# A change to a kernel

A Trainium2 kernel in raw Bass for eight cores. Each change is traced through the code before it is run; then its result is given, and at the end why.

## The inputs

From the reference program:

~~~python
kernel_name = 'mk_prb_d1_jaxref_1024_2764e6'
~~~

The reference program's inputs, by name, type and shape, before any split over the cores:

~~~text
L0_attn_x: float32 [8, 4096, 1024]
L0_attn_W_in: float32 [4192, 1024]
L0_attn_W_dt: float32 [2048, 64]
L0_attn_b_dt: float32 [2048]
L0_attn_A_log: float32 [2048, 16]
L0_attn_D: float32 [2048]
L0_attn_conv_w: float32 [2048, 1, 4]
L0_attn_conv_b: float32 [2048]
L0_attn_W_out: float32 [1024, 2048]
L0_attn_ln_g: float32 [1024]
L0_attn_ln_b: float32 [1024]
L0_ffn_CB: float32 [1024, 1024]
L0_ffn_SCB: float32 [1024]
L0_ffn_bias: float32 [1024]
~~~

## The kernel

This version passes the check below. Parts that the changes do not touch are left out, as marked.

~~~python
import math
import numpy as np
from contextlib import ExitStack
import concourse.bass as bass
import concourse.mybir as mybir
from concourse.bass_utils import run_bass_kernel_spmd
F32 = mybir.dt.float32
F32R = mybir.dt.float32r
BF16 = mybir.dt.bfloat16
AF = mybir.ActivationFunctionType
ALU = mybir.AluOpType
L, D, DI, NS, RK = 4096, 1024, 2048, 16, 64
NJ = DI // 128
NK = D // 128
T = 1024
NW = L // T
NTB = T // 128
NSTEP = NW * NJ
NG = NSTEP * NS
NB = NG // 4
NH = 4
LAG = 3
EPS = 1e-5
def build_nc():
    nc = bass.Bass("TRN2", target_bir_lowering=False)
    def din(name, shape):
        return nc.dram_tensor(name, shape, F32, kind="ExternalInput").ap()
    def dscr(name, shape, dtype):
        return nc.dram_tensor(name, shape, dtype, kind="Internal").ap()
# ... lines 30 to 42 left out
    out = nc.dram_tensor("out", [L, D], F32, kind="ExternalOutput").ap()
    h_WoU = dscr("h_WoU", [12, 128, 4 * 512], BF16)
    h_xnT = dscr("h_xnT", [128, NK, L], BF16)
    h_yg = dscr("h_yg", [128, NJ, L], BF16)
    h_Wx = dscr("h_Wx", [NJ, 128, NK * 128], BF16)
    h_Wz = dscr("h_Wz", [NJ, 128, NK * 128], BF16)
    h_dt = dscr("h_dt", [NW, 128, T], BF16)
    stk = ExitStack()
    ent = stk.enter_context
    with stk:
        def sem(name):
            return ent(nc.semaphore(name))
        def sb(name, shape, dtype):
            return ent(nc.sbuf_tensor(name, shape, dtype))
        pX, pY, pXS, pCV, pDT, pLN, pZ, pOU, pT = [sem(n) for n in (
            "pX", "pY", "pXS", "pCV", "pDT", "pLN", "pZ", "pOU", "pT")]
        aC, aE, aXS, aU, aDT, aZ, aYS, aOA, aOB, aST, aRS, aSM, aS2, aR2, aSQ, aV, aFR = [sem(n) for n in (
            "aC", "aE", "aXS", "aU", "aDT", "aZ", "aYS", "aOA", "aOB", "aST", "aRS", "aSM", "aS2", "aR2", "aSQ", "aV", "aFR")]
        vC, vS, vK, vTI, vXN, vBD, vR, vT2, vO = [sem(n) for n in (
            "vC", "vS", "vK", "vTI", "vXN", "vBD", "vR", "vT2", "vO")]
        gK, gHU, gDT, gDTU, gYG, gBD, gTI, gXN, gR, gT2, gO, gSEQ, gXB, gFF, gLN, gDD, gCD = [sem(n) for n in (
            "gK", "gHU", "gDT", "gDTU", "gYG", "gBD", "gTI", "gXN", "gR", "gT2", "gO", "gSEQ", "gXB", "gFF", "gLN", "gDD", "gCD")]
        qC, qCW, qWS, qXW, qXL, qLN, qWx, qWz = [sem(n) for n in (
            "qC", "qCW", "qWS", "qXW", "qXL", "qLN", "qWx", "qWz")]
        qWxs, qWzs, qWxl, qWzl, qDS, qDL = [sem(n) for n in ("qWxs", "qWzs", "qWxl", "qWzl", "qDS", "qDL")]
        qX1 = [sem("qX1a"), sem("qX1b"), sem("qX1c")]
        qT = [sem("qTa"), sem("qTb")]
        qXS = [sem("qXSa"), sem("qXSb")]
        qH = [sem("qHa"), sem("qHb"), sem("qHc"), sem("qHd")]
        qYS = [sem("qYSa"), sem("qYSb")]
        qDT = [sem("qDTa"), sem("qDTb")]
        qWO = [sem("qWO" + c) for c in "abcdef"]
# ... lines 75 to 83 left out
        identb = sb("identb", [128, 128], BF16)
# ... lines 85 to 88 left out
        Wpre = sb("Wpre", [128, NK, 160], BF16)
# ... lines 90 to 97 left out
        st1 = sb("st1", [128, NW * NTB, 4], F32)
        dtp = sb("dtp", [128, T], BF16)
        dte = sb("dte", [128, 128], BF16)
        CB = [sb("CB_a", [128, NTB, 2 * NS], BF16), sb("CB_b", [128, NTB, 2 * NS], BF16)]
        BD = sb("BD", [128, NS, NTB, 128], BF16)
        CD = sb("CD", [128, NS, NTB, 128], BF16)
        xs = sb("xs", [128, T + 4], F32R)
        hist = sb("hist", [128, NJ, 3], F32R)
        kdiag = sb("kdiag", [128, 4, 128], F32R)
# ... lines 107 to 110 left out
        dtuT = [sb("dtuT_a", [128, NTB, 128], BF16), sb("dtuT_b", [128, NTB, 128], BF16)]
        sz = [sb("sz_a", [128, T], BF16), sb("sz_b", [128, T], BF16)]
        dA = [sb("dA_" + c, [128, T], F32) for c in "abc"]
        hb = sb("hb", [128, NH, T], BF16)
        hT = [sb("hT_" + c, [128, NTB, 128], BF16) for c in "abcd"]
        carry = sb("carry", [128, NJ * NS], F32)
        ysb = sb("ysb", [128, T], F32)
        ygt = sb("ygt", [128, NJ, 128], BF16)
        xnt = sb("xnt", [128, NK, 128], BF16)
        xres = sb("xres", [128, D], F32)
        rr = sb("rr", [128, D], F32)
        ff = sb("ff", [128, D], F32)
        st2 = sb("st2", [128, 8], F32)
        pXt = [ent(nc.psum_tensor("pX_a", [128, T], F32)), ent(nc.psum_tensor("pX_b", [128, T], F32))]
        pYt = ent(nc.psum_tensor("pY_t", [128, T], F32))
        pM = ent(nc.psum_tensor("pM_t", [128, T], F32))
        M0, M1 = pM[:, 0:512], pM[:, 512:1024]
        block = ent(nc.Block())
        def ln1_step(s):
            if 2 <= s < 2 + NTB:
                return NTB + s - 2
            w, jj = divmod(s + 1, NJ)
            return (w + 1) * NTB + jj // 2 if 1 <= w < NW - 1 and jj % 2 == 0 else None
        def lnsmall_step(s):
            return ln1_step(s - 1)
        def o_step(s):
            return s - NJ if NJ <= s < NSTEP else None
        def ln2_step(s):
            q = o_step(s - 1)
            return q // 2 if q is not None and q % 2 == 1 else None
        def first_phase(s):
            if (s + 1) % NJ == 0:
                return ("x", s + 1) if s + 1 < NSTEP else (None, None)
            return "z", s
        def later_phase(s):
            if s % NJ == NJ - 2:
                return "z", s + 1
            return ("x", s + 2) if s + 2 < NSTEP else (None, None)
        NOQ = (NW - 1) * NJ
        NOT = NOQ // 2
        def tok(i):
            return slice(i * 128, (i + 1) * 128)
        def xin_of(i):
            return (ff, xres)[i % 2] if i < NTB else ff
        def xn_of(i):
            return (xn, sz[0])[i % 2] if i < NTB else xn
        def x1_wait(eng, i):
            if i < NTB:
                eng.wait_ge(qX1[i % 2], 16 * (i // 2 + 1))
            else:
                eng.wait_ge(qX1[2], 16 * (i - NTB + 1))
        def T_wait(eng, i):
            if i < NTB:
                eng.wait_ge(qT[i % 2], 16 * (i // 2 + 1))
            else:
                eng.wait_ge(qT[0], 16 * (NTB // 2 + i - NTB + 1))
        def yt_wait(eng, i):
            if i < NOT:
                eng.wait_ge(qYT[0], 16 * (i + 1))
            else:
                k = i - NOT
                eng.wait_ge(qYT[k % 2], 16 * ((NOT if k % 2 == 0 else 0) + k // 2 + 1))
        def x2_wait(eng, i):
            if i < NOT:
                eng.wait_ge(qX2[0], 16 * (i + 1))
            else:
                k = i - NOT
                eng.wait_ge(qX2[k % 2], 16 * ((NOT if k % 2 == 0 else 0) + k // 2 + 1))
        def wo_units(q):
            e = q % 2
            return [6 * e + r for r in range(6)] if q // 2 % 2 == 0 else [11 - 6 * e - r for r in range(6)]
        def o_half(q):
            return wo_units(q)[0] // 6
        def ff_first(q):
            return q // 2 % 2 == 0
# ... lines 186 to 202 left out
        def wo_tail(u):
            if u < 6:
                return wo[wo_slot[u]][:]
            k = u - 6
            return BD[:].rearrange("p a b c -> p (a b c)")[:, k * 2048:(k + 1) * 2048].rearrange("p (k o) -> p k o", o=512)
        @block.sync
        def _(sync):
# ... lines 210 to 217 left out
            for i in range(NTB):
                sync.wait_ge(vXN, i + 1)
                sync.dma_start_transpose(out=xnT[:, :, tok(i)], in_=xn_of(i)[:]).then_inc(qT[i % 2], 16)
                if i + 2 < NTB:
                    sync.dma_start(out=xin_of(i)[:], in_=x[tok(i + 2), :]).then_inc(qX1[i % 2], 16)
                T_wait(sync, i)
                sync.dma_start(out=h_xnT[:, :, tok(i)], in_=xnT[:, :, tok(i)]).then_inc(qXS[0], 16)
            def wo_load(l):
                if l >= len(wo_loads):
                    return
                unit, slot, use = wo_loads[l]
                if use is None:
                    sync.wait_ge(qWS, 16 * 12)
                else:
                    sync.wait_ge(pOU, use + 1)
                src = h_WoU[unit].rearrange("p (k o) -> p k o", o=512)
                sync.dma_start(out=wo[slot][:], in_=src).then_inc(qWO[slot], 16)
            def turn_h(g):
                sync.wait_ge(vS, g + 1)
                if g >= NH:
                    sync.wait_ge(pY, g - NH + 1)
                sync.dma_start_transpose(out=hT[g % NH][:], in_=hb[:, g % NH, :]).then_inc(qH[g % NH], 16)
            def wx_keep(p):
                if p < NJ:
                    sync.wait_ge(qWx, 16 * (p + 1))
                    sync.dma_start(out=h_Wx[p].rearrange("p (k c) -> p k c", c=128), in_=wx[:]).then_inc(qWxs, 16)
            def wz_keep(p):
                if p < NJ:
                    sync.wait_ge(qWz, 16 * (p + 1))
                    sync.dma_start(out=h_Wz[p].rearrange("p (k c) -> p k c", c=128), in_=wz[:]).then_inc(qWzs, 16)
            def wx_load(p):
                if NJ <= p < NSTEP:
                    sync.wait_ge(qWxs, 16 * NJ)
                    sync.wait_ge(pXS, 2 * p)
                    sync.dma_start(out=wx[:], in_=h_Wx[p % NJ].rearrange("p (k c) -> p k c", c=128)).then_inc(qWxl, 16)
            def wz_load(p):
                if NJ <= p < NSTEP:
                    sync.wait_ge(qWzs, 16 * NJ)
                    sync.wait_ge(pZ, 2 * p)
                    sync.dma_start(out=wz[:], in_=h_Wz[p % NJ].rearrange("p (k c) -> p k c", c=128)).then_inc(qWzl, 16)
            for s in range(-1, NSTEP):
                w, j = divmod(s, NJ)
                p = s + 1
                i = ln1_step(s - 1)
# ... lines 262 to 264 left out
                if i is not None:
                    sync.wait_ge(gXN, i - NTB + 1)
                    if i > NTB:
                        sync.wait_ge(pLN, i)
                        sync.wait_ge(qXS[1], 16 * (i - NTB))
                    sync.dma_start_transpose(out=xnTt[:], in_=xn[:]).then_inc(qT[0], 16)
                if s == -1:
                    wx_keep(0)
                for n in range(NS):
                    if s >= 0:
                        turn_h(16 * s + n)
                    if q is not None and q % 2 == 0 and n in (13, 15):
                        wo_load(6 + 3 * q + (n - 13) // 2)
                    if q is not None and q % 2 == 1 and n in (1, 4, 6, 8):
                        wo_load(6 + 3 * (q - 1) + {1: 2, 4: 3, 6: 4, 8: 5}[n])
                    if s == NJ - 1 and n in (5, 7, 9, 11, 13, 15):
                        wo_load((n - 5) // 2)
                    if q is not None and q % 2 == 0 and n == (7 if j == 0 else 1):
                        t = q // 2
                        if t >= 1:
                            sync.wait_ge(pOU, 6 * q)
                        if t % NTB == 0:
                            for k in range(2):
# ... lines 288 to 320 left out
                    if n == 12 and j == NJ - 2 and s >= 0 and w + 1 < NW:
                        sync.wait_ge(pZ, 2 * s + 4)
                        sync.wait_ge(qXS[1], 16 * NTB * (w + 1))
                        sync.dma_start(out=xnT[:], in_=h_xnT[:, :, (w + 1) * T:(w + 2) * T]).then_inc(qXW, 16)
                    if n == 14 and ts is not None:
                        sync.wait_ge(aSM, ts + 1)
                        sync.dma_start(out=h_dt[ts // NTB][:, tok(ts % NTB)], in_=dte[:]).then_inc(qDS, 16)
            sync.wait_ge(pX, NG)
            for u in (8, 9, 10, 11, 6, 7):
                sync.dma_start(out=wo_tail(u), in_=h_WoU[u].rearrange("p (k o) -> p k o", o=512)).then_inc(qWT, 16)
            for k in range(2):
                sync.wait_ge(qYS[k], 16 * (NSTEP // 2))
            sync.wait_ge(pOU, 6 * NOQ)
            sync.dma_start(out=ygt_tail[0], in_=h_yg[:, :, tok(NOT)]).then_inc(qYT[0], 16)
            sync.wait_ge(pY, NG)
            sync.dma_start(out=ygt_tail[1], in_=h_yg[:, :, tok(NOT + 1)]).then_inc(qYT[1], 16)
            for k in range(NTB):
                i = NOT + k
                if k + 2 < NTB:
                    sync.wait_ge(pT, 2 * k + 1)
                    sync.dma_start(out=ygt_tail[k % 2], in_=h_yg[:, :, tok(i + 2)]).then_inc(qYT[k % 2], 16)
                sync.wait_ge(vO, k + 1)
                sync.dma_start(out=out[tok(i), :], in_=out_tail[k % 2][:]).then_inc(qO[k % 2], 16)
# ... lines 344 to 347 left out
        def _(tensor):
            tensor.wait_ge(qCW, 32)
            tensor.wait_ge(vC, 1)
            def ln_small(i):
                src = xnT[:, :, tok(i)] if i < NTB else xnTt[:]
                ps = (M0, M1)[i % 2] if i < NTB else M1
                T_wait(tensor, i)
                for k in range(NK):
                    tensor.matmul(ps[:, 0:128], Wpre[:, k, 0:128], src[:, k, :], start=(k == 0), stop=(k == NK - 1))
                for k in range(NK):
                    ins = tensor.matmul(ps[:, 128:160], src[:, k, :], Wpre[:, k, 128:160], start=(k == 0), stop=(k == NK - 1))
                ins.then_inc(pLN, 1)
            for i in range(NTB):
                if i >= 2:
                    tensor.wait_ge(aSM, i - 1)
                ln_small(i)
            tensor.wait_ge(aSM, NTB)
            def do_X(g):
                s, n = divmod(g, NS)
# ... lines 367 to 379 left out
            def do_y(g):
                s, n = divmod(g, NS)
                w = s // NJ
                if n == 0:
                    if s >= 1:
                        tensor.wait_ge(aYS, s)
                    tensor.wait_ge(gDD, s + 1)
                    for h in range(2):
                        hs = slice(h * 512, (h + 1) * 512)
                        for r in range(2):
                            tensor.matmul(pYt[:, hs], ddiag[:, r, :], ut[:, hs], start=(r == 0), stop=False)
                if s % NJ == 0:
                    tensor.wait_ge(gCD, NS * w + n + 1)
                tensor.wait_ge(qH[g % NH], 16 * (g // NH + 1))
                for tb in range(NTB):
                    ins = tensor.matmul(pYt[:, tok(tb)], hT[g % NH][:, tb, :], CD[:, n, tb, :], start=False, stop=(n == NS - 1 and tb % 4 == 3))
                ins.then_inc(pY, 1)
            def project(kind, p, h, ks):
                wt = wx if kind == "x" else wz
                for k in ks:
                    ins = tensor.matmul((M0, M1)[h], wt[:, k, :], xnT[:, k, h * 512:(h + 1) * 512], start=(k == 0), stop=(k == NK - 1))
                if ks[-1] == NK - 1 and kind == "z":
                    ins.then_inc(pZ, 1)
                if ks[-1] == NK - 1 and kind == "x":
                    ins.then_inc(pXS, 1)
            def weights_wait(kind, p):
                first, later = (qWx, qWxl) if kind == "x" else (qWz, qWzl)
                if p < NJ:
                    tensor.wait_ge(first, 16 * (p + 1))
                else:
                    tensor.wait_ge(later, 16 * (p - NJ + 1))
                if kind == "x" and p >= 1 and p % NJ == 0:
                    tensor.wait_ge(qXW, 16 * (p // NJ))
            def evacuated(kind, p, h):
                if kind == "x":
                    tensor.wait_ge(aXS, 2 * p + h + 1)
                elif kind == "z":
                    tensor.wait_ge(aZ, 2 * p + h + 1)
            def half_tile(q, m0, m1):
                units = wo_units(q)
                for m in range(m0, m1):
                    r, k = divmod(m, 4)
                    unit = units[r]
                    slot, count = wo_use[6 * q + r]
                    split = 8 if ff_first(q) else 16
                    if k == 0:
                        tensor.wait_ge(qWO[slot], 16 * count)
                    c = unit % 6
                    lhs = xnt[:, 4 * c + k, :] if c < 2 else ygt[:, 4 * (c - 2) + k, :]
                    ins = tensor.matmul(M0 if m < split else M1, lhs, wo[slot][:, k, :], start=(m in (0, split)), stop=(m in (split - 1, 23)))
                    if k == 3:
                        ins.then_inc(pOU, 1)
            for s in range(-1, NSTEP):
# ... lines 433 to 440 left out
                for n in range(NS):
# ... lines 442 to 504 left out
                        m0, m1 = {11: (0, 4), 12: (4, 10), 13: (10, 17), 14: (17, 24)}[n] if i is not None else {
                            11: (0, 6), 12: (6, 12), 13: (12, 18), 14: (18, 24)}[n]
                        half_tile(q, m0, m1)
                    if 0 <= 16 * s + n - LAG:
                        do_y(16 * s + n - LAG)
            for g in range(NG - LAG, NG):
                do_y(g)
            tensor.wait_ge(aYS, NSTEP)
            tensor.wait_ge(aOA, NOQ)
            tensor.wait_ge(aOB, NOQ)
            tensor.wait_ge(vS, NG)
            for k in range(NTB):
                i = NOT + k
# ... lines 518 to 536 left out
        def _(scalar):
# ... lines 538 to 540 left out
            def stats(src, dst, k, junk=xn):
                scalar.activation(out=junk[:], in_=src, func=AF.Square, accum_out=dst[:, 1:2]).then_inc(aSQ, 1)
                scalar.wait_ge(aSQ, k + 1)
                return scalar.activation(out=junk[:], in_=src, func=AF.Identity, accum_out=dst[:, 0:1])
            def rstd(dst, src, mid, eps, done, k):
                scalar.activation(out=mid, in_=src, func=AF.Ln, scale=cns[:, 0:1], bias=eps).then_inc(done, 1)
                scalar.wait_ge(done, 2 * k + 1)
                scalar.activation(out=dst, in_=mid, func=AF.Exp, scale=-0.5).then_inc(done, 1)
            def rstd1(i):
                scalar.activation(out=st[:, 4:5], in_=st[:, 3:4], func=AF.Ln, scale=cns[:, 0:1], bias=cns[:, 1:2]).then_inc(aRS, 1)
                scalar.wait_ge(aRS, 2 * i + 1)
                scalar.activation(out=st1[:, i, 2:3], in_=st[:, 4:5], func=AF.Exp, scale=0.5)
                scalar.activation(out=st1[:, i, 3:4], in_=st[:, 4:5], func=AF.Exp, bias=cns[:, 3:4])
                scalar.activation(out=st1[:, i, 0:1], in_=st[:, 4:5], func=AF.Exp, scale=-0.5).then_inc(aRS, 1)
            def ln_small(i):
                wb = (i // NTB) % 2
                ps = (M0, M1)[i % 2] if i < NTB else M1
                scalar.wait_ge(pLN, i + 1)
                if i > NTB:
                    scalar.wait_ge(qDS, 16 * (i - NTB))
                scalar.copy(out=dtp[:, tok(i)] if i < NTB else dte[:], in_=ps[:, 0:128])
                scalar.copy(out=CB[wb][:, i % NTB, :], in_=ps[:, 128:160]).then_inc(aSM, 1)
            def take_x(p, h):
                scalar.wait_ge(pXS, 2 * p + h + 1)
                if p >= 1:
                    scalar.wait_ge(pCV, 2 * p)
                    scalar.wait_ge(gHU, p)
                scalar.copy(out=xs[:, 3 + h * 512:3 + (h + 1) * 512], in_=pM[:, h * 512:(h + 1) * 512]).then_inc(aXS, 1)
            def take_z(p):
                for h in range(2):
                    hs = slice(h * 512, (h + 1) * 512)
                    scalar.wait_ge(pZ, 2 * p + h + 1)
                    if p >= 2:
                        scalar.wait_ge(qYS[p % 2], 16 * (p // 2))
                    scalar.activation(out=sz[p % 2][:, hs], in_=pM[:, hs], func=AF.Silu).then_inc(aZ, 1)
            def take_u(p):
                for h in range(2):
                    hs = slice(h * 512, (h + 1) * 512)
                    scalar.wait_ge(pCV, 2 * p + h + 1)
                    if p >= 1:
                        scalar.wait_ge(pY, 16 * (p - 1) + 1)
                        scalar.wait_ge(gDTU, p)
                    scalar.activation(out=ut[:, hs], in_=pM[:, hs], func=AF.Silu,
                                      bias=convb[:, p % NJ:p % NJ + 1]).then_inc(aU, 1)
# ... lines 585 to 599 left out
            for s in range(-1, NSTEP + 1):
# ... lines 601 to 610 left out
                for n in range(NS):
# ... lines 612 to 619 left out
                    if n in (0, 1) and qp is not None:
# ... lines 621 to 628 left out
                        else:
                            if qp >= 1:
                                scalar.wait_ge(gR, qp)
                            scalar.activation(out=ff[:, 0:512], in_=(M0, M1)[n], func=AF.Identity, scale=st1[:, qp // 2, 2:3],
                                              bias=st1[:, qp // 2, 1:2]).then_inc((aOA, aOB)[n], 1)
                    if n == 4 and s >= 1:
                        scalar.wait_ge(pY, 16 * s)
                        scalar.wait_ge(aDT, min(s + 1, NSTEP))
                        if s >= 2:
                            scalar.wait_ge(gYG, s - 1)
                        scalar.copy(out=ysb[:], in_=pYt[:]).then_inc(aYS, 1)
                    if n == 4 and kind1 == "x":
                        take_x(p1, 0)
# ... lines 642 to 646 left out
                    if n == 8 and more:
                        scalar.wait_ge(pDT, p + 1)
                        if s >= 1:
                            scalar.wait_ge(gYG, s)
                        scalar.activation(out=ysb[:], in_=pM[:], func=AF.Abs, bias=bdt[:, pj:pj + 1]).then_inc(aV, 1)
                        if p >= 1:
                            scalar.wait_ge(qDT[(p - 1) % 2], 16 * ((p - 1) // 2 + 1))
                        scalar.activation(out=dtu[:], in_=pM[:], func=AF.Relu, bias=bdt[:, pj:pj + 1]).then_inc(aFR, 1)
                    if n == 9 and more:
                        scalar.wait_ge(aV, 2 * p + 1)
                        scalar.activation(out=ysb[:], in_=ysb[:], func=AF.Exp, scale=-1.0).then_inc(aV, 1)
                        scalar.wait_ge(aV, 2 * p + 2)
                        scalar.activation(out=dt[p % 2][:], in_=ysb[:], func=AF.Ln, bias=cns[:, 2:3]).then_inc(aDT, 1)
# ... lines 660 to 689 left out
        def _(vector):
# ... lines 691 to 703 left out
            for i in range(NTB):
# ... lines 705 to 714 left out
                vector.tensor_scalar(out=xn_of(i)[:], in0=xin_of(i)[:], scalar1=st[:, 2:3], scalar2=st1[:, i, 0:1],
                                     op0=ALU.add, op1=ALU.mult).then_inc(vXN, 1)
            vector.wait_ge(aSM, NTB)
            for n in range(NS):
                vector.tensor_tensor(out=BD[:, n, :, :], in0=identb[:].unsqueeze(1).to_broadcast([128, NTB, 128]),
                                     in1=CB[0][:, :, NS + n].unsqueeze(2).to_broadcast([128, NTB, 128]), op=ALU.mult).then_inc(vBD, 1)
            def scan(g):
                s, n = divmod(g, NS)
                w, j = divmod(s, NJ)
                vector.wait_ge(pX, g + 1)
                vector.wait_ge(aE, g + 1)
                if g >= NH:
                    vector.wait_ge(qH[g % NH], 16 * (g // NH))
                if n % 4 == 0 and g >= 4:
                    vector.wait_ge(vK, tiny + min(g // 4, NB - 4 * NJ))
                first = 0.0 if w == 0 else carry[:, j * NS + n:j * NS + n + 1]
                vector.tensor_tensor_scan(out=hb[:, g % NH, :], data0=dA[g % 3][:], data1=pXt[g % 2][:],
                                          initial=first, op0=ALU.mult, op1=ALU.add).then_inc(vS, 1)
            def end_batch(b):
                vector.wait_ge(vS, 4 * b + 4)
                vector.tensor_reduce(out=carry[:, 4 * b % (NJ * NS):4 * b % (NJ * NS) + 4], in_=hb[:, :, T - 1:T],
                                     axis=mybir.AxisListType.X, op=ALU.max).then_inc(vK, 1)
            for g in range(NG):
                scan(g)
                if g % 4 == 3 and g < NG - NJ * NS:
                    end_batch(g // 4)
            vector.wait_ge(gLN, 1)
            small = tiny + NB - 4 * NJ
            for k in range(NTB):
# ... lines 744 to 781 left out
        def _(gpsimd):
# ... lines 783 to 785 left out
            def wx_load(p):
                if p >= NJ:
                    return
                if p >= 1:
                    gpsimd.wait_ge(pXS, 2 * p)
                    gpsimd.wait_ge(qWxs, 16 * p)
                gpsimd.dma_start(out=wx[:], in_=Wx[p % NJ].rearrange("p (k c) -> p k c", c=128)).then_inc(qWx, 16)
            def wz_load(p):
                if p >= NJ:
                    return
                if p >= 1:
                    gpsimd.wait_ge(pZ, 2 * p)
                    gpsimd.wait_ge(qWzs, 16 * p)
                gpsimd.dma_start(out=wz[:], in_=Wz[p % NJ].rearrange("p (k c) -> p k c", c=128)).then_inc(qWz, 16)
            def build_BD(w, n):
                gpsimd.wait_ge(pX, 16 * (NJ * w - 1) + n + 1)
                gpsimd.tensor_tensor(out=BD[:, n, :, :], in0=identb[:].unsqueeze(1).to_broadcast([128, NTB, 128]),
                                     in1=CB[w % 2][:, :, NS + n].unsqueeze(2).to_broadcast([128, NTB, 128]),
                                     op=ALU.mult).then_inc(gBD, 1)
            def build_CD(w, n):
                if w >= 1:
                    gpsimd.wait_ge(pY, 16 * (NJ * w - 1) + n + 1)
                gpsimd.tensor_tensor(out=CD[:, n, :, :], in0=identb[:].unsqueeze(1).to_broadcast([128, NTB, 128]),
                                     in1=CB[w % 2][:, :, n].unsqueeze(2).to_broadcast([128, NTB, 128]),
                                     op=ALU.mult).then_inc(gCD, 1)
            def build(w, n0, n1):
                for n in range(n0, n1):
                    if n < NS:
                        build_BD(w, n)
                    if n >= 4:
                        build_CD(w, n - 4)
            def row_stats(t, done):
                gpsimd.tensor_scalar(out=t[:, 2:3], in0=t[:, 0:1], scalar1=-1.0 / D, scalar2=0.0,
                                     op0=ALU.mult, op1=ALU.add).then_inc(gSEQ, 1)
                gpsimd.wait_ge(gSEQ, seq + 1)
                gpsimd.tensor_scalar(out=t[:, 3:4], in0=t[:, 0:1], scalar1=t[:, 2:3], scalar2=t[:, 1:2],
                                     op0=ALU.mult, op1=ALU.add).then_inc(done, 1)
            wx_load(0)
            wz_load(0)
            gpsimd.wait_ge(vC, 2)
            for s in range(-1, NSTEP + 1):
# ... lines 827 to 835 left out
                if more:
# ... lines 837 to 840 left out
                    if p >= 1:
                        gpsimd.wait_ge(gHU, p)
                    gpsimd.tensor_copy(out=xs[:, 0:3], in_=hist[:, pj, 0:3]).then_inc(gK, 1)
                if s == 0:
                    for n in range(NS):
                        build_CD(0, n)
                if qp is not None:
                    i = qp // 2
                    hs = slice(o_half(qp) * 512, (o_half(qp) + 1) * 512)
# ... lines 850 to 877 left out
                    wz_load(s + 1)
                if turn:
                    build(w + 1, 0, 3)
                if j == 0 and 1 <= s < NSTEP:
                    build(w, 14, 20)
                if 1 <= s:
                    gpsimd.wait_ge(aYS, s)
                    gpsimd.wait_ge(aZ, 2 * s)
                    pv = s - 1
                    vw, vj = divmod(pv, NJ)
                    gpsimd.tensor_tensor(out=sz[pv % 2][:], in0=ysb[:], in1=sz[pv % 2][:], op=ALU.mult).then_inc(gYG, 1)
                    gpsimd.wait_ge(gYG, s)
                    gpsimd.dma_start(out=h_yg[:, vj, vw * T:(vw + 1) * T], in_=sz[pv % 2][:]).then_inc(qYS[pv % 2], 16)
                if more:
                    if p >= 1:
                        gpsimd.wait_ge(pY, 16 * (p - 1) + 1)
                    gpsimd.tensor_tensor(out=ddiag[:], in0=identb[:].unsqueeze(1).to_broadcast([128, 2, 128]),
                                         in1=Dhl[:, pj, :].unsqueeze(2).to_broadcast([128, 2, 128]), op=ALU.mult).then_inc(gDD, 1)
                if turn:
                    build(w + 1, 3, 6)
                if t2 is not None:
                    gpsimd.wait_ge(aS2, t2 + 1)
                    row_stats(st2, gT2)
                    seq += 1
                if more:
                    gpsimd.wait_ge(aDT, p + 1)
                    gpsimd.tensor_tensor(out=dt[p % 2][:], in0=dt[p % 2][:], in1=dtu[:], op=ALU.add).then_inc(gDT, 1)
                    gpsimd.wait_ge(gDT, p + 1)
                    gpsimd.tensor_tensor(out=dtu[:], in0=dt[p % 2][:], in1=ut[:], op=ALU.mult).then_inc(gDTU, 1)
                if t1 is not None:
                    gpsimd.wait_ge(aST, t1 + 1)
                    row_stats(st, gTI)
                    seq += 1
# ... lines 911 to 946 left out
                if s == 4:
                    gpsimd.wait_ge(qLN, 16 * 4)
                    gpsimd.tensor_scalar(out=scb[:], in0=scb[:], scalar1=1.0 / 127.0, scalar2=0.0, op0=ALU.mult, op1=ALU.add)
                    gpsimd.tensor_tensor(out=lnb[:], in0=lnb[:], in1=rr[:], op=ALU.add).then_inc(gLN, 1)
                    gpsimd.wait_ge(gLN, 1)
                if turn:
                    build(w + 1, 10, 14)
            for k in range(NTB):
                i = NOT + k
                if k == 0:
                    gpsimd.wait_ge(gO, NOT)
                if k == 1:
                    gpsimd.wait_ge(vS, NG)
                if k >= 2:
                    gpsimd.wait_ge(vO, k - 1)
# ... lines 962 to 971 left out
def _prep(inputs):
    W_in = inputs["L0_attn_W_in"]
    Wo = inputs["L0_attn_W_out"]
    CB = inputs["L0_ffn_CB"]
    def blocks(m):
        return m.reshape(NJ, 128, NK, 128).transpose(0, 3, 2, 1).reshape(NJ, 128, NK * 128)
    B_w, C_w, dt_w = W_in[2 * DI:2 * DI + NS], W_in[2 * DI + NS:2 * DI + 2 * NS], W_in[2 * DI + 2 * NS:]
    pre = np.concatenate([dt_w, dt_w, C_w, B_w], axis=0)
    Wdt = inputs["L0_attn_W_dt"].T
    units = []
    for h in range(2):
        hs = slice(h * 512, (h + 1) * 512)
# ... lines 984 to 1015 left out
~~~

## The check

Each version is built for the chip and then run in the instruction-level simulator with its race detector on. The run must end, and the outputs must be finite and agree with the reference within bounds. A version can fail by a data race, a semaphore race, a deadlock, NaN or inf, wrong values, a read of memory that it has not written, or a refusal by the build. The simulator fills memory that was never written with NaN and refuses most reads of bytes that still belong to an earlier tile.

## Change 1, to the kernel above

~~~diff
--- before.py
+++ after.py
@@ -18,7 +18,8 @@
 NSTEP = NW * NJ
 NG = NSTEP * NS
 NB = NG // 4
-NH = 4
+NT = 12
+NH = 3
 LAG = 3
 EPS = 1e-5
 def build_nc():
@@ -43,6 +44,7 @@
     out = nc.dram_tensor("out", [L, D], F32, kind="ExternalOutput").ap()
     h_WoU = dscr("h_WoU", [12, 128, 4 * 512], BF16)
     h_xnT = dscr("h_xnT", [128, NK, L], BF16)
+    h_C = dscr("h_C", [NW, 4, T], BF16)
     h_yg = dscr("h_yg", [128, NJ, L], BF16)
     h_Wx = dscr("h_Wx", [NJ, 128, NK * 128], BF16)
     h_Wz = dscr("h_Wz", [NJ, 128, NK * 128], BF16)
@@ -54,21 +56,22 @@
             return ent(nc.semaphore(name))
         def sb(name, shape, dtype):
             return ent(nc.sbuf_tensor(name, shape, dtype))
-        pX, pY, pXS, pCV, pDT, pLN, pZ, pOU, pT = [sem(n) for n in (
-            "pX", "pY", "pXS", "pCV", "pDT", "pLN", "pZ", "pOU", "pT")]
+        pX, pY, pYK, pXS, pCV, pDT, pLN, pZ, pOU, pT = [sem(n) for n in (
+            "pX", "pY", "pYK", "pXS", "pCV", "pDT", "pLN", "pZ", "pOU", "pT")]
         aC, aE, aXS, aU, aDT, aZ, aYS, aOA, aOB, aST, aRS, aSM, aS2, aR2, aSQ, aV, aFR = [sem(n) for n in (
             "aC", "aE", "aXS", "aU", "aDT", "aZ", "aYS", "aOA", "aOB", "aST", "aRS", "aSM", "aS2", "aR2", "aSQ", "aV", "aFR")]
         vC, vS, vK, vTI, vXN, vBD, vR, vT2, vO = [sem(n) for n in (
             "vC", "vS", "vK", "vTI", "vXN", "vBD", "vR", "vT2", "vO")]
-        gK, gHU, gDT, gDTU, gYG, gBD, gTI, gXN, gR, gT2, gO, gSEQ, gXB, gFF, gLN, gDD, gCD = [sem(n) for n in (
-            "gK", "gHU", "gDT", "gDTU", "gYG", "gBD", "gTI", "gXN", "gR", "gT2", "gO", "gSEQ", "gXB", "gFF", "gLN", "gDD", "gCD")]
+        gK, gHU, gDT, gDTU, gYG, gBD, gTI, gXN, gR, gT2, gO, gSEQ, gXB, gFF, gLN, gDD, gCD, gH = [sem(n) for n in (
+            "gK", "gHU", "gDT", "gDTU", "gYG", "gBD", "gTI", "gXN", "gR", "gT2", "gO", "gSEQ", "gXB", "gFF", "gLN", "gDD", "gCD", "gH")]
         qC, qCW, qWS, qXW, qXL, qLN, qWx, qWz = [sem(n) for n in (
             "qC", "qCW", "qWS", "qXW", "qXL", "qLN", "qWx", "qWz")]
         qWxs, qWzs, qWxl, qWzl, qDS, qDL = [sem(n) for n in ("qWxs", "qWzs", "qWxl", "qWzl", "qDS", "qDL")]
+        qCS, qCB = sem("qCS"), sem("qCB")
         qX1 = [sem("qX1a"), sem("qX1b"), sem("qX1c")]
         qT = [sem("qTa"), sem("qTb")]
         qXS = [sem("qXSa"), sem("qXSb")]
-        qH = [sem("qHa"), sem("qHb"), sem("qHc"), sem("qHd")]
+        qH = [sem("qHa"), sem("qHb"), sem("qHc")]
         qYS = [sem("qYSa"), sem("qYSb")]
         qDT = [sem("qDTa"), sem("qDTb")]
         qWO = [sem("qWO" + c) for c in "abcdef"]
@@ -98,9 +101,10 @@
         st1 = sb("st1", [128, NW * NTB, 4], F32)
         dtp = sb("dtp", [128, T], BF16)
         dte = sb("dte", [128, 128], BF16)
-        CB = [sb("CB_a", [128, NTB, 2 * NS], BF16), sb("CB_b", [128, NTB, 2 * NS], BF16)]
+        CB = [sb("CB_a", [128, NTB, NT + NS], BF16), sb("CB_b", [128, NTB, NT + NS], BF16)]
         BD = sb("BD", [128, NS, NTB, 128], BF16)
-        CD = sb("CD", [128, NS, NTB, 128], BF16)
+        CD = sb("CD", [128, NT, NTB, 128], BF16)
+        Cbc = sb("Cbc", [128, 4, T], BF16)
         xs = sb("xs", [128, T + 4], F32R)
         hist = sb("hist", [128, NJ, 3], F32R)
         kdiag = sb("kdiag", [128, 4, 128], F32R)
@@ -111,10 +115,11 @@
         dtuT = [sb("dtuT_a", [128, NTB, 128], BF16), sb("dtuT_b", [128, NTB, 128], BF16)]
         sz = [sb("sz_a", [128, T], BF16), sb("sz_b", [128, T], BF16)]
         dA = [sb("dA_" + c, [128, T], F32) for c in "abc"]
-        hb = sb("hb", [128, NH, T], BF16)
-        hT = [sb("hT_" + c, [128, NTB, 128], BF16) for c in "abcd"]
+        hb = sb("hb", [128, 5, T], BF16)
+        hT = [sb("hT_" + c, [128, NTB, 128], BF16) for c in "abc"]
         carry = sb("carry", [128, NJ * NS], F32)
         ysb = sb("ysb", [128, T], F32)
+        Cev = ysb[0:4, 0:64].bitcast(BF16)
         ygt = sb("ygt", [128, NJ, 128], BF16)
         xnt = sb("xnt", [128, NK, 128], BF16)
         xres = sb("xres", [128, D], F32)
@@ -146,10 +151,22 @@
             if s % NJ == NJ - 2:
                 return "z", s + 1
             return ("x", s + 2) if s + 2 < NSTEP else (None, None)
+        def kept(n):
+            return n % 4 == 3
+        def t_count(g):
+            s, n = divmod(g, NS)
+            return NT * s + 3 * (n // 4) + n % 4
+        def hb_of(g):
+            return (0, 4)[g // 4 % 2] if kept(g % NS) else 1 + g % 4
+        def carry_of(g):
+            j, n = g // NS % NJ, g % NS
+            return j * NS + n // 4 * 4 + hb_of(g) - n // 4 % 2
         NOQ = (NW - 1) * NJ
         NOT = NOQ // 2
         def tok(i):
             return slice(i * 128, (i + 1) * 128)
+        def h_C_of(i):
+            return h_C[i // NTB][:, tok(i % NTB)]
         def xin_of(i):
             return (ff, xres)[i % 2] if i < NTB else ff
         def xn_of(i):
@@ -222,6 +239,17 @@
                     sync.dma_start(out=xin_of(i)[:], in_=x[tok(i + 2), :]).then_inc(qX1[i % 2], 16)
                 T_wait(sync, i)
                 sync.dma_start(out=h_xnT[:, :, tok(i)], in_=xnT[:, :, tok(i)]).then_inc(qXS[0], 16)
+                if i >= 1:
+                    sync.wait_ge(aSM, i)
+                    sync.dma_start(out=h_C_of(i - 1), in_=Cev).then_inc(qCS, 16)
+            sync.wait_ge(aSM, NTB)
+            sync.dma_start(out=h_C_of(NTB - 1), in_=Cev).then_inc(qCS, 16)
+            def cbc_load(w, k):
+                sync.wait_ge(qCS, 16 * NTB * (w + 1))
+                if w >= 1:
+                    sync.wait_ge(gH, 4 * (NJ * w - 1) + k + 1)
+                src = h_C[w, k:k + 1, :].to_broadcast([128, T])
+                sync.dma_start(out=Cbc[:, k, :], in_=src).then_inc(qCB, 16)
             def wo_load(l):
                 if l >= len(wo_loads):
                     return
@@ -233,10 +261,11 @@
                 src = h_WoU[unit].rearrange("p (k o) -> p k o", o=512)
                 sync.dma_start(out=wo[slot][:], in_=src).then_inc(qWO[slot], 16)
             def turn_h(g):
+                tc = t_count(g)
                 sync.wait_ge(vS, g + 1)
-                if g >= NH:
-                    sync.wait_ge(pY, g - NH + 1)
-                sync.dma_start_transpose(out=hT[g % NH][:], in_=hb[:, g % NH, :]).then_inc(qH[g % NH], 16)
+                if tc >= NH:
+                    sync.wait_ge(pY, tc - NH + 1)
+                sync.dma_start_transpose(out=hT[tc % NH][:], in_=hb[:, hb_of(g), :]).then_inc(qH[tc % NH], 16)
             def wx_keep(p):
                 if p < NJ:
                     sync.wait_ge(qWx, 16 * (p + 1))
@@ -255,6 +284,8 @@
                     sync.wait_ge(qWzs, 16 * NJ)
                     sync.wait_ge(pZ, 2 * p)
                     sync.dma_start(out=wz[:], in_=h_Wz[p % NJ].rearrange("p (k c) -> p k c", c=128)).then_inc(qWzl, 16)
+            for k in range(4):
+                cbc_load(0, k)
             for s in range(-1, NSTEP):
                 w, j = divmod(s, NJ)
                 p = s + 1
@@ -271,15 +302,19 @@
                 if s == -1:
                     wx_keep(0)
                 for n in range(NS):
-                    if s >= 0:
+                    if s >= 0 and not kept(n):
                         turn_h(16 * s + n)
+                    if s >= 0 and j == NJ - 1 and w + 1 < NW and n in (10, 14):
+                        cbc_load(w + 1, (n - 10) // 4)
+                    if s >= 1 and j == 0 and n in (2, 6):
+                        cbc_load(w, 2 + (n - 2) // 4)
                     if q is not None and q % 2 == 0 and n in (13, 15):
                         wo_load(6 + 3 * q + (n - 13) // 2)
                     if q is not None and q % 2 == 1 and n in (1, 4, 6, 8):
                         wo_load(6 + 3 * (q - 1) + {1: 2, 4: 3, 6: 4, 8: 5}[n])
                     if s == NJ - 1 and n in (5, 7, 9, 11, 13, 15):
                         wo_load((n - 5) // 2)
-                    if q is not None and q % 2 == 0 and n == (7 if j == 0 else 1):
+                    if q is not None and q % 2 == 0 and n == (10 if j == 0 else 1):
                         t = q // 2
                         if t >= 1:
                             sync.wait_ge(pOU, 6 * q)
@@ -322,8 +357,9 @@
                         sync.wait_ge(pZ, 2 * s + 4)
                         sync.wait_ge(qXS[1], 16 * NTB * (w + 1))
                         sync.dma_start(out=xnT[:], in_=h_xnT[:, :, (w + 1) * T:(w + 2) * T]).then_inc(qXW, 16)
-                    if n == 14 and ts is not None:
+                    if n == 13 and ts is not None:
                         sync.wait_ge(aSM, ts + 1)
+                        sync.dma_start(out=h_C_of(ts), in_=Cev).then_inc(qCS, 16)
                         sync.dma_start(out=h_dt[ts // NTB][:, tok(ts % NTB)], in_=dte[:]).then_inc(qDS, 16)
             sync.wait_ge(pX, NG)
             for u in (8, 9, 10, 11, 6, 7):
@@ -332,7 +368,8 @@
                 sync.wait_ge(qYS[k], 16 * (NSTEP // 2))
             sync.wait_ge(pOU, 6 * NOQ)
             sync.dma_start(out=ygt_tail[0], in_=h_yg[:, :, tok(NOT)]).then_inc(qYT[0], 16)
-            sync.wait_ge(pY, NG)
+            sync.wait_ge(pY, NT * NSTEP)
+            sync.wait_ge(pYK, 4 * NSTEP)
             sync.dma_start(out=ygt_tail[1], in_=h_yg[:, :, tok(NOT + 1)]).then_inc(qYT[1], 16)
             for k in range(NTB):
                 i = NOT + k
@@ -355,7 +392,9 @@
                 for k in range(NK):
                     tensor.matmul(ps[:, 0:128], Wpre[:, k, 0:128], src[:, k, :], start=(k == 0), stop=(k == NK - 1))
                 for k in range(NK):
-                    ins = tensor.matmul(ps[:, 128:160], src[:, k, :], Wpre[:, k, 128:160], start=(k == 0), stop=(k == NK - 1))
+                    tensor.matmul(ps[:, 128:156], src[:, k, :], Wpre[:, k, 128:156], start=(k == 0), stop=(k == NK - 1))
+                for k in range(NK):
+                    ins = tensor.matmul(ps[0:4, 160:288], Wpre[:, k, 156:160], src[:, k, :], start=(k == 0), stop=(k == NK - 1))
                 ins.then_inc(pLN, 1)
             for i in range(NTB):
                 if i >= 2:
@@ -388,12 +427,19 @@
                         hs = slice(h * 512, (h + 1) * 512)
                         for r in range(2):
                             tensor.matmul(pYt[:, hs], ddiag[:, r, :], ut[:, hs], start=(r == 0), stop=False)
+                tc = t_count(g)
                 if s % NJ == 0:
-                    tensor.wait_ge(gCD, NS * w + n + 1)
-                tensor.wait_ge(qH[g % NH], 16 * (g // NH + 1))
+                    tensor.wait_ge(gCD, NT * w + tc - NT * s + 1)
+                tensor.wait_ge(qH[tc % NH], 16 * (tc // NH + 1))
                 for tb in range(NTB):
-                    ins = tensor.matmul(pYt[:, tok(tb)], hT[g % NH][:, tb, :], CD[:, n, tb, :], start=False, stop=(n == NS - 1 and tb % 4 == 3))
+                    ins = tensor.matmul(pYt[:, tok(tb)], hT[tc % NH][:, tb, :], CD[:, tc % NT, tb, :], start=False, stop=False)
                 ins.then_inc(pY, 1)
+            def do_y_kept(b):
+                tensor.wait_ge(gH, b + 1)
+                for h in range(2):
+                    hs = slice(h * 512, (h + 1) * 512)
+                    ins = tensor.matmul(pYt[:, hs], identb[:], hb[:, hb_of(4 * b + 3), hs], start=False, stop=(b % 4 == 3))
+                ins.then_inc(pYK, 1)
             def project(kind, p, h, ks):
                 wt = wx if kind == "x" else wz
                 for k in ks:
@@ -505,10 +551,16 @@
                         m0, m1 = {11: (0, 4), 12: (4, 10), 13: (10, 17), 14: (17, 24)}[n] if i is not None else {
                             11: (0, 6), 12: (6, 12), 13: (12, 18), 14: (18, 24)}[n]
                         half_tile(q, m0, m1)
-                    if 0 <= 16 * s + n - LAG:
+                    if 0 <= 16 * s + n - LAG and not kept((n - LAG) % NS):
                         do_y(16 * s + n - LAG)
-            for g in range(NG - LAG, NG):
-                do_y(g)
+                    if s >= 0 and n in (8, 13):
+                        do_y_kept(4 * s + (n - 8) // 5)
+                    if s >= 1 and n in (1, 2):
+                        do_y_kept(4 * s - 3 + n)
+            do_y(NG - 3)
+            do_y(NG - 2)
+            do_y_kept(NB - 2)
+            do_y_kept(NB - 1)
             tensor.wait_ge(aYS, NSTEP)
             tensor.wait_ge(aOA, NOQ)
             tensor.wait_ge(aOB, NOQ)
@@ -559,7 +611,10 @@
                 if i > NTB:
                     scalar.wait_ge(qDS, 16 * (i - NTB))
                 scalar.copy(out=dtp[:, tok(i)] if i < NTB else dte[:], in_=ps[:, 0:128])
-                scalar.copy(out=CB[wb][:, i % NTB, :], in_=ps[:, 128:160]).then_inc(aSM, 1)
+                if i >= 1:
+                    scalar.wait_ge(qCS, 16 * i)
+                scalar.copy(out=Cev, in_=ps[0:4, 160:288])
+                scalar.copy(out=CB[wb][:, i % NTB, :], in_=ps[:, 128:156]).then_inc(aSM, 1)
             def take_x(p, h):
                 scalar.wait_ge(pXS, 2 * p + h + 1)
                 if p >= 1:
@@ -578,7 +633,7 @@
                     hs = slice(h * 512, (h + 1) * 512)
                     scalar.wait_ge(pCV, 2 * p + h + 1)
                     if p >= 1:
-                        scalar.wait_ge(pY, 16 * (p - 1) + 1)
+                        scalar.wait_ge(pY, NT * (p - 1) + 1)
                         scalar.wait_ge(gDTU, p)
                     scalar.activation(out=ut[:, hs], in_=pM[:, hs], func=AF.Silu,
                                       bias=convb[:, p % NJ:p % NJ + 1]).then_inc(aU, 1)
@@ -632,7 +687,10 @@
                             scalar.activation(out=ff[:, 0:512], in_=(M0, M1)[n], func=AF.Identity, scale=st1[:, qp // 2, 2:3],
                                               bias=st1[:, qp // 2, 1:2]).then_inc((aOA, aOB)[n], 1)
                     if n == 4 and s >= 1:
-                        scalar.wait_ge(pY, 16 * s)
+                        scalar.wait_ge(pY, NT * s)
+                        scalar.wait_ge(pYK, 4 * s)
+                        if lnsmall_step(s - 1) is not None:
+                            scalar.wait_ge(qCS, 16 * (lnsmall_step(s - 1) + 1))
                         scalar.wait_ge(aDT, min(s + 1, NSTEP))
                         if s >= 2:
                             scalar.wait_ge(gYG, s - 1)
@@ -717,22 +775,26 @@
             vector.wait_ge(aSM, NTB)
             for n in range(NS):
                 vector.tensor_tensor(out=BD[:, n, :, :], in0=identb[:].unsqueeze(1).to_broadcast([128, NTB, 128]),
-                                     in1=CB[0][:, :, NS + n].unsqueeze(2).to_broadcast([128, NTB, 128]), op=ALU.mult).then_inc(vBD, 1)
+                                     in1=CB[0][:, :, NT + n].unsqueeze(2).to_broadcast([128, NTB, 128]), op=ALU.mult).then_inc(vBD, 1)
             def scan(g):
                 s, n = divmod(g, NS)
                 w, j = divmod(s, NJ)
                 vector.wait_ge(pX, g + 1)
                 vector.wait_ge(aE, g + 1)
-                if g >= NH:
-                    vector.wait_ge(qH[g % NH], 16 * (g // NH))
+                tc = t_count(g)
+                if kept(n) and g >= 8:
+                    vector.wait_ge(pYK, g // 4 - 1)
+                if not kept(n) and tc >= NH:
+                    vector.wait_ge(qH[tc % NH], 16 * (tc // NH))
                 if n % 4 == 0 and g >= 4:
                     vector.wait_ge(vK, tiny + min(g // 4, NB - 4 * NJ))
-                first = 0.0 if w == 0 else carry[:, j * NS + n:j * NS + n + 1]
-                vector.tensor_tensor_scan(out=hb[:, g % NH, :], data0=dA[g % 3][:], data1=pXt[g % 2][:],
+                first = 0.0 if w == 0 else carry[:, carry_of(g):carry_of(g) + 1]
+                vector.tensor_tensor_scan(out=hb[:, hb_of(g), :], data0=dA[g % 3][:], data1=pXt[g % 2][:],
                                           initial=first, op0=ALU.mult, op1=ALU.add).then_inc(vS, 1)
             def end_batch(b):
                 vector.wait_ge(vS, 4 * b + 4)
-                vector.tensor_reduce(out=carry[:, 4 * b % (NJ * NS):4 * b % (NJ * NS) + 4], in_=hb[:, :, T - 1:T],
+                c0 = 4 * b % (NJ * NS)
+                vector.tensor_reduce(out=carry[:, c0:c0 + 4], in_=hb[:, b % 2:b % 2 + 4, T - 1:T],
                                      axis=mybir.AxisListType.X, op=ALU.max).then_inc(vK, 1)
             for g in range(NG):
                 scan(g)
@@ -800,20 +862,29 @@
             def build_BD(w, n):
                 gpsimd.wait_ge(pX, 16 * (NJ * w - 1) + n + 1)
                 gpsimd.tensor_tensor(out=BD[:, n, :, :], in0=identb[:].unsqueeze(1).to_broadcast([128, NTB, 128]),
-                                     in1=CB[w % 2][:, :, NS + n].unsqueeze(2).to_broadcast([128, NTB, 128]),
+                                     in1=CB[w % 2][:, :, NT + n].unsqueeze(2).to_broadcast([128, NTB, 128]),
                                      op=ALU.mult).then_inc(gBD, 1)
             def build_CD(w, n):
                 if w >= 1:
-                    gpsimd.wait_ge(pY, 16 * (NJ * w - 1) + n + 1)
-                gpsimd.tensor_tensor(out=CD[:, n, :, :], in0=identb[:].unsqueeze(1).to_broadcast([128, NTB, 128]),
-                                     in1=CB[w % 2][:, :, n].unsqueeze(2).to_broadcast([128, NTB, 128]),
+                    gpsimd.wait_ge(pY, NT * (NJ * w - 1) + t_count(n) + 1)
+                gpsimd.tensor_tensor(out=CD[:, t_count(n), :, :], in0=identb[:].unsqueeze(1).to_broadcast([128, NTB, 128]),
+                                     in1=CB[w % 2][:, :, t_count(n)].unsqueeze(2).to_broadcast([128, NTB, 128]),
                                      op=ALU.mult).then_inc(gCD, 1)
             def build(w, n0, n1):
                 for n in range(n0, n1):
                     if n < NS:
                         build_BD(w, n)
-                    if n >= 4:
+                    if n >= 4 and not kept(n - 4):
                         build_CD(w, n - 4)
+            def times_C(b):
+                s, k = divmod(b, 4)
+                gpsimd.wait_ge(vS, 4 * b + 4)
+                if s < NSTEP - NJ:
+                    gpsimd.wait_ge(vK, NTB + b + 1)
+                if s % NJ == 0:
+                    gpsimd.wait_ge(qCB, 16 * (4 * (s // NJ) + k + 1))
+                h = hb[:, hb_of(4 * b + 3), :]
+                gpsimd.tensor_tensor(out=h, in0=h, in1=Cbc[:, k, :], op=ALU.mult).then_inc(gH, 1)
             def row_stats(t, done):
                 gpsimd.tensor_scalar(out=t[:, 2:3], in0=t[:, 0:1], scalar1=-1.0 / D, scalar2=0.0,
                                      op0=ALU.mult, op1=ALU.add).then_inc(gSEQ, 1)
@@ -841,9 +912,12 @@
                     if p >= 1:
                         gpsimd.wait_ge(gHU, p)
                     gpsimd.tensor_copy(out=xs[:, 0:3], in_=hist[:, pj, 0:3]).then_inc(gK, 1)
+                if s >= 1:
+                    times_C(4 * s - 1)
                 if s == 0:
                     for n in range(NS):
-                        build_CD(0, n)
+                        if not kept(n):
+                            build_CD(0, n)
                 if qp is not None:
                     i = qp // 2
                     hs = slice(o_half(qp) * 512, (o_half(qp) + 1) * 512)
@@ -878,8 +952,6 @@
                     wz_load(s + 1)
                 if turn:
                     build(w + 1, 0, 3)
-                if j == 0 and 1 <= s < NSTEP:
-                    build(w, 14, 20)
                 if 1 <= s:
                     gpsimd.wait_ge(aYS, s)
                     gpsimd.wait_ge(aZ, 2 * s)
@@ -890,20 +962,26 @@
                     gpsimd.dma_start(out=h_yg[:, vj, vw * T:(vw + 1) * T], in_=sz[pv % 2][:]).then_inc(qYS[pv % 2], 16)
                 if more:
                     if p >= 1:
-                        gpsimd.wait_ge(pY, 16 * (p - 1) + 1)
+                        gpsimd.wait_ge(pY, NT * (p - 1) + 1)
                     gpsimd.tensor_tensor(out=ddiag[:], in0=identb[:].unsqueeze(1).to_broadcast([128, 2, 128]),
                                          in1=Dhl[:, pj, :].unsqueeze(2).to_broadcast([128, 2, 128]), op=ALU.mult).then_inc(gDD, 1)
+                if 0 <= s < NSTEP:
+                    times_C(4 * s)
+                if j == 0 and 1 <= s < NSTEP:
+                    build(w, 14, 20)
                 if turn:
                     build(w + 1, 3, 6)
-                if t2 is not None:
-                    gpsimd.wait_ge(aS2, t2 + 1)
-                    row_stats(st2, gT2)
-                    seq += 1
                 if more:
                     gpsimd.wait_ge(aDT, p + 1)
                     gpsimd.tensor_tensor(out=dt[p % 2][:], in0=dt[p % 2][:], in1=dtu[:], op=ALU.add).then_inc(gDT, 1)
                     gpsimd.wait_ge(gDT, p + 1)
                     gpsimd.tensor_tensor(out=dtu[:], in0=dt[p % 2][:], in1=ut[:], op=ALU.mult).then_inc(gDTU, 1)
+                if 0 <= s < NSTEP:
+                    times_C(4 * s + 1)
+                if t2 is not None:
+                    gpsimd.wait_ge(aS2, t2 + 1)
+                    row_stats(st2, gT2)
+                    seq += 1
                 if t1 is not None:
                     gpsimd.wait_ge(aST, t1 + 1)
                     row_stats(st, gTI)
@@ -951,6 +1029,8 @@
                     gpsimd.wait_ge(gLN, 1)
                 if turn:
                     build(w + 1, 10, 14)
+                if 0 <= s < NSTEP:
+                    times_C(4 * s + 2)
             for k in range(NTB):
                 i = NOT + k
                 if k == 0:
@@ -976,7 +1056,8 @@
     def blocks(m):
         return m.reshape(NJ, 128, NK, 128).transpose(0, 3, 2, 1).reshape(NJ, 128, NK * 128)
     B_w, C_w, dt_w = W_in[2 * DI:2 * DI + NS], W_in[2 * DI + NS:2 * DI + 2 * NS], W_in[2 * DI + 2 * NS:]
-    pre = np.concatenate([dt_w, dt_w, C_w, B_w], axis=0)
+    turned = [n for n in range(NS) if n % 4 != 3]
+    pre = np.concatenate([dt_w, dt_w, C_w[turned], B_w, C_w[3::4]], axis=0)
     Wdt = inputs["L0_attn_W_dt"].T
     units = []
     for h in range(2):
~~~

### Trace

1. The diff, in order.
- NT=12, NH=3; new DRAM `h_C`; new semaphores `pYK`, `gH`, `qCS`, `qCB`; `qH` becomes three.
- CB narrows to 28 columns, CD to 12 blocks; new `Cbc`; `hb` has 5 slots, `hT` 3; `Cev` aliases `ysb[0:4, 0:64]` as bf16 [4,128].
- New helpers `kept`, `t_count`, `hb_of`, `carry_of`, `h_C_of`.
- sync: C stores, `cbc_load`, new `turn_h` counts, ygt load moved from n=7 to n=10, dte store moved from n=14 to n=13.
- tensor: third group in `ln_small`, `do_y` by tc, `do_y_kept`.
- scalar: `Cev` copy, new waits at n=4.
- vector: scan slots and carry columns.
- gpsimd: `times_C`, fewer CD builds, `build(w, 14, 20)` and t2 `row_stats` moved.
- `_prep`: column order.

2. Do slots and carry columns agree? Batch 0 uses hb 1,2,3 and kept 0; batch 1 uses 1,2,3 and kept 4. `end_batch` reads `hb[:, b % 2:b % 2 + 4]`: 0..3, then 1..4. `carry_of` for n=0..3 gives 1,2,3,0; for n=4..7 it gives 4, 5, 6, 7 (kept 4+4-1=7). Writer and reader agree.

3. Reuse of the turned slots. tc%3 = n%4, since 12 is a multiple of 3. Scan tc=3 (g=4) waits `qH[0]` 16, which is the transpose of tc=0. `turn_h` at tc=3 waits pY 1, which is `do_y` of tc=0. A middle trip, g=520 (s=32, n=8): tc=390, qH[0] at 2080, pY at 388. The last turned one is tc=767. Closed.

4. Reuse of the kept slots. Scan g=11 (b=2) waits pYK 1, i.e. `do_y_kept(0)`. At g=1023, b=255, it waits pYK 254, which is batch 253. `times_C` writes a kept slot in place while `end_batch` reads its last column: `vK` NTB+b+1 orders that if `tiny` equals NTB; the lines that set `tiny` are left out. The last window has no `end_batch`, matching `s < NSTEP - NJ`.

5. PE accumulation. For step s the kept batches come at n=8, n=13, then n=1 and n=2 of step s+1, before `do_y` of the next step issues its `start` at n=3, which also waits aYS. The closing matmul is b%4==3. Tail: NG-3 and NG-2, then NB-2 and NB-1, so pY ends at 768 and pYK at 256. Closed.

6. Deadlock? Scan n=11 needs pYK 4s+1, so PE n=8, so `times_C(4s)`, which needs scan n=3 and the ddiag wait of pY 12s+1 (PE n=3). Scan n=15 needs PE n=13 and `times_C(4s+1)`, which follows aDT from scalar n=9. No cycle on printed lines. The consumer of gT2 is left out.

7. The third `ln_small` group writes `ps[0:4, 160:288]`, inside one 512-column bank, after the second group has finished. The Trainium skill's PSUM page says `first_mm` clears bits over the bank and not data, so the finished columns survive. Stationary 128x4 and moving 128x128 are legal. 12+16+4 columns of `pre` match 128:156 and 156:160. Closed.

8. Who may overwrite `Cev` while a store reads it? In the prologue, `scalar.wait_ge(qCS, 16 * i)` precedes copy i, so stores 0 to 6 are ordered. Store 7 is issued after aSM 8 and takes qCS to 128. In the steady loop the n=4 copy into `ysb` waits `qCS` through `lnsmall_step(s - 1)`, but only under `s >= 1`. The first write of `ysb` after the prologue is at s=-1, n=8: `scalar.activation(out=ysb[:], in_=pM[:], func=AF.Abs, ...)`. It waits only `pDT` 1, because `s >= 1` guards the gYG wait.

9. Does pDT 1 imply qCS 128 by another road? Its chain starts at PE's `wait_ge(aSM, NTB)`, which is the same event that releases the store and not its completion. Then x projection 0 needs `qWx` 16 from gpsimd's `wx_load(0)`; `take_x(0)` has p=0 and waits only pXS; `take_u(0)` waits only pCV; the dt matmul takes dtp, written by scalar. Sync itself waits qCS 128 in `cbc_load(0, 0)`, and later posts qWxs through `wx_keep(0)`, but that feeds `wx_load(1)`, which projection x 1 needs. By `later_phase(-1)` that is the later phase. No printed line carries qCS 128 to the Abs. An unchanged left-out line cannot itself name the new semaphore; it could only help through a call of `ln_small` or through a later sync event. So the DMA's read of `ysb[0:4, 0:64]` and the Abs write of the same bytes look unordered. The DMA page's warning applies: a completion semaphore is the only ordering available.

10. `qCB`. The four prologue `cbc_load(0, k)` wait only qCS 128 and go out together, all on one semaphore. `times_C(0)` waits 16, `times_C(1)` 32, and so on. Can another load's increments meet 16? By the count alone they could: the skill's DMA page warns that two DMAs in flight sharing a semaphore can fill one another's count. In later windows k=0 and k=1 are separated by gH, which does not require load k=0 to have landed. That is a semaphore race if nothing shows gpsimd that the loads have landed before it waits, first consumed at `times_C(0)` in step 0, after aDT 2 and therefore after the Abs of p=0 has run.

11. Other `ysb` reuse: at s=3..10 the store at n=13 is met by the n=4 wait of the following step. The scalar position of `ln_small` in the loop is left out; it has to follow n=9.

12. Weighing. Two faults are suspected: the unguarded Abs at s=-1 against the store of C tile 7, and the shared `qCB`. The first is met earlier and leaves no order on any schedule by the printed lines; the second comes at step 0. The forecast is a data race on `ysb`, with a semaphore race on `qCB` as the close second.

Verdict before the run: it fails with a data race (chance of passing: 13 in 100).

### Result

The version failed with a data race.

~~~text
RaceCondition: Single-core race (core 0)
WRITE(ysb) without proper synchronization with prior op READ(ysb) that updates qCS to 128, but this WRITE only waited on qCS >= 112. The prior op is SDMA packets on HWDGE queue of SP (qSPDynamicHW) engines 0,1,2,3 (#37 on engine 0).
Prior Instruction I-107 :  SP DMACopy out=[dt.bfloat16@h_C_set+896:[[1024, 4], [1, 128]]] in=[dt.bfloat16@ysb_set:[[2048, 4], [1, 128]]] queue=qSPDynamicHW mode=Copy oob_is_err=True cce_op=AluOpType.bypass single_packet=False ant_dge_precooked=True  update:S[qCS]+=16
Current Instruction I-27498 : ACT Activation out=[dt.float32@ysb_set:[[1024, 128], [1, 1024]]] in=[dt.float32@pM_t_set:[[1024, 128], [1, 1024]], dt.float32@bdt_set:[[16, 128], [1, 1]], 1, 0] func=ActivationFunctionType.Abs  update:S[aV]++1
~~~

## Trying a fix

Steps 8 and 9 found this fault. I-107 is the store of C tile 7, taking `qCS` to 128; I-27498 is the Abs at s=-1, ordered only by copy 7's `qCS` 112. It needs a wait for 128; if step 10 is right, its shared `qCB` needs its loads serialised.

~~~diff
--- before.py
+++ after.py
@@ -249,4 +249,6 @@
                 if w >= 1:
                     sync.wait_ge(gH, 4 * (NJ * w - 1) + k + 1)
+                if w >= 1 or k >= 1:
+                    sync.wait_ge(qCB, 16 * (4 * w + k))
                 src = h_C[w, k:k + 1, :].to_broadcast([128, T])
                 sync.dma_start(out=Cbc[:, k, :], in_=src).then_inc(qCB, 16)
@@ -707,4 +709,6 @@
                         if s >= 1:
                             scalar.wait_ge(gYG, s)
+                        if s == -1:
+                            scalar.wait_ge(qCS, 16 * NTB)
                         scalar.activation(out=ysb[:], in_=pM[:], func=AF.Abs, bias=bdt[:, pj:pj + 1]).then_inc(aV, 1)
                         if p >= 1:
~~~

The Abs now follows the landing of store 7, and the next `qCS` increment follows a later `aSM`. Each `qCB` load is issued after all earlier ones have landed, so an increment that `times_C` does not count comes after those it counts. Neither wait depends on work behind it, so no cycle arises. The remaining risk is the value of `tiny` and the place of the scalar `ln_small` in the loop, both in left-out lines, or a hidden later fault. Chance of passing: 66 in 100.

The patched version passed the check.

The run confirms that the two waits together pass; the patched version was not run on a chip. The `qCS` wait cures the fault. The `qCB` hunk was tested neither alone nor against a message that names `qCB`, so the runs do not prove "needs its loads serialised"; a semaphore for each k would also separate the counts. The hunk gives up the overlap of the four prologue loads. The risks named for `tiny` and `ln_small` were guesses at left-out lines.

## Why change 1 failed

The deciding rule is that of the Trainium skill's page "DMA: Bandwidth & Descriptors": a DMA's data movement is known to be finished only at the full semaphore count. Before the change no DMA reads `ysb` ahead of the first Abs, and that version passed with the same Abs line.

On a chip a late store could carry Abs results into `h_C`. The work in between makes that improbable, but nothing orders it (not run).

The trace in hindsight. The forecast was right: the first run reports the data race that steps 8 and 9 found. Step 9 rested partly on left-out tensor lines, which that result settles.

Step 10 is false about `times_C(0)` "in step 0, after aDT 2". The call `times_C(4 * s)` stands before that step's `gpsimd.wait_ge(aDT, p + 1)`; with p = s + 1, only aDT 1, from s = -1, precedes it. That still puts it after the first Abs.

No message names `qCB`, and the patched version serialises its loads. The runs therefore do not bear out "That is a semaphore race" in step 10, or the second of the "Two faults" in step 12, as something that this check reports. The increments of loads 1 to 3 are ordered neither after the wait for 16 nor after the increments of load 0, but the store of `wx_keep(0)` follows all four loads on SP's queue, and gpsimd waits for its `qWxs` 16 in `wx_load(1)` before `times_C(0)`. By the DMA page each engine's increment lands only after that engine's earlier writes, so the four loads have landed by then, and the added order is not needed for that wait.

Steps 4 (`tiny`), 6 (gT2) and 11 (`ln_small` position) rested on left-out lines.

To carry over. When a buffer gains an alias that a DMA reads, check that every later engine write of the aliased bytes, the first loop trip included, is ordered after the last store's full count, by its own wait or through another engine that waited; waits inside the producer's loop cover only the earlier stores.
